# A change to a kernel

A Trainium2 kernel in raw Bass. Each change is traced through the code before it is run; then its result is given, and at the end why.

## The inputs

From the reference program:

~~~python
kernel_name = 'mk_flamingo_gated_d1_seqx_r8_8b3bd0'
~~~

The reference program's inputs, by name, type and shape:

~~~text
x: float32 [2, 256, 256]
ctx_512: float32 [2, 512, 64]
g_xattn: float32 [1]
g_ffn: float32 [1]
L0_xattn_Wq: float32 [256, 256]
L0_xattn_Wkv_expand: float32 [512, 64]
L0_xattn_Wout: float32 [256, 256]
L0_ffn_router_weight: float32 [64, 256]
L0_ffn_gate_up_proj: float32 [64, 256, 192]
L0_ffn_down_proj: float32 [64, 96, 256]
~~~

## The kernel

This version passes the check below. Parts that the changes do not touch are left out, as marked.

~~~python
from contextlib import ExitStack
import concourse.bass as bass
from concourse import mybir
ALU = mybir.AluOpType
ACT = mybir.ActivationFunctionType
AX = mybir.AxisListType
F32 = mybir.dt.float32
BF16 = mybir.dt.bfloat16
F32R = mybir.dt.float32r
U32 = mybir.dt.uint32
P = 128
B, S, H = 2, 256, 256
NH, HD, L = 16, 16, 64
E, I, TOPK, CAP = 64, 96, 8, 128
TILES = B * S // P
QT = S // P
KC = H // P
HP = 32
GROUPS = NH * HD // P
RESERVED = 32
HEADS = B * NH
# ... lines 22 to 67 stand in the diff
            return stack.enter_context(nc.sbuf_tensor(name, shape, dt))
# ... lines 69 to 76 stand in the diff
        xn = sb("xn", [P, TILES, H])
        ident = sb("ident", [P, P])
        mask = sb("mask", [P, 3 * P])
        slot1 = sb("slot1", [P, P], BF16)
        earlier = sb("earlier", [P, P], BF16)
        ones = sb("ones", [P, P], BF16)
        tokens = sb("tokens", [P, TILES * P])
        ids = sb("ids", [P, TILES, E, IDS], BF16)
        gates = sb("gates", [P, 2])
        head_rows = sb("head_rows", [P, P // HD])
        tgates = sb("tgates", [P, 2])
        eps = sb("eps", [P, 1])
        stats = sb("stats", [P, TILES, 6])
        mv = sb("mv", [P, TILES, 2])
        std = sb("std", [P, TILES])
        rstd = sb("rstd", [P, TILES])
        rmin = sb("rmin", [P, HEADS, QT])
        rsum = sb("rsum", [P, HEADS, QT])
        rrec = sb("rrec", [P, HEADS, QT])
        place1 = sb("place1", [P, TILES, E])
        slot_token = sb("slot_token", [P, E], U32)
        slot_weight = sb("slot_weight", [P, E])
        row8 = sb("row8", [P, ROWS], U32)
        router_sb = sb("router_sb", [E, H])
        rT = sb("rT", [P, KC, E])
        expert_far = sb("expert_far", [P, EARLY])
        xe = sb("xe", [P, XE_RING, H])
# ... lines 104 to 118 stand in the diff
                a = tensor[0:parts, used[0]:used[0] + n]
                used[0] += n
                assert used[0] <= words
                return a if dt == F32 else a.bitcast(dt)
            return take
        take = carver(gate_w[:, RESERVED:E, :].rearrange("p e n -> p (e n)"), (E - RESERVED) * KC * 2 * I)
# ... lines 125 to 127 left out
        xnT = take(KC * B * S).rearrange("p (k t) -> p k t", k=KC)
        take = carver(xe[:].rearrange("p r n -> p (r n)"), XE_RING * H)
        wqT = take(KC * H).rearrange("p (k n) -> p k n", k=KC)
        ctxT = take(B * S, parts=L)
        take = carver(work, WORK)
        wq_sb = take(KC * H).rearrange("p (o i) -> p o i", o=KC)
# ... lines 134 to 141 left out
        take = carver(work, WORK)
# ... lines 143 to 145 left out
        take = carver(work, WORK)
        attT = take(4 * S).rearrange("p (g t) -> p g t", g=4)
        xn2T = [take(KC * P).rearrange("p (k t) -> p k t", k=KC) for _ in range(2)]
        take = carver(work, WORK)
        onehot = [take(TILES * P // 2, BF16).rearrange("p (t s) -> p t s", t=TILES) for _ in range(2)]
        y_sb = [take(H) for _ in range(Y_RING)]
        xeT = [take(KC * P).rearrange("p (k t) -> p k t", k=KC) for _ in range(2)]
        sil = [take(I) for _ in range(2)]
        hid = [take(I) for _ in range(2)]
        hT = [take(P, parts=I) for _ in range(2)]
        take(2816 - 2688)
        rp = take(TILES * E).rearrange("p (t e) -> p t e", t=TILES)
        rp2 = take(TILES * E).rearrange("p (t e) -> p t e", t=TILES)
        rrest = take(TILES * E).rearrange("p (t e) -> p t e", t=TILES)
        rselb = take(TILES * E // 2, BF16).rearrange("p (t e) -> p t e", t=TILES)
        top = take(TILES * TOPK).rearrange("p (t k) -> p t k", t=TILES)
        rstat = take(4 * TILES).rearrange("p (n t) -> p n t", n=4)
# ... lines 163 to 176 stand in the diff
        wout_padded = sem("wout_padded")
        xn_done, xnT_done = sem("xn_done"), sem("xnT_done")
        std_done, var_done = sem("std_done"), sem("var_done")
        k_mm, v_mm, v_done, q_mm, q_done = sem("k_mm"), sem("v_mm"), sem("v_done"), sem("q_mm"), sem("q_done")
        scored, masked, exped, probs_turned = (sem(n) for n in ("scored", "masked", "exped", "probs_turned"))
        inverted, scaled = sem("inverted"), sem("scaled")
        probT_act, probT_dve, pv_done = (sem(n) for n in ("probT_act", "probT_dve", "pv_done"))
        attT_done, projected, x1_done = (sem(n) for n in ("attT_done", "projected", "x1_done"))
        tanh_done, xn2_done, xn2_stored = sem("tanh_done"), sem("xn2_done"), sem("xn2_stored")
        xn2_turned, xn2T_done, logits_done = sem("xn2_turned"), sem("xn2T_done"), sem("logits_done")
        shifted, routed, selected, counted, placed = (
# ... lines 188 to 201 stand in the diff
        n_consts = [0]
        x_tiles = x.rearrange("b (t p) h -> p (b t) h", p=P)
        out_tiles = out.rearrange("b (t p) h -> p (b t) h", p=P)
        block = stack.enter_context(nc.Block())
        @block.sync
        def _(sp):
            sp.dma_start(x_sb[:], x_tiles).then_inc(x_in, 16)
            sp.dma_start(wkv_sb, wkv.rearrange("(r p) l -> p r l", p=P)).then_inc(wkv_in, 16)
            for b in range(B):
                sp.dma_start(ctx_sb[:, QT * b:QT * b + QT, :],
                             ctx_kv[b, 0:S, :].rearrange("(t p) l -> p t l", p=P)).then_inc(ctx_in, 16)
            sp.dma_start(wq_sb, wq.rearrange("(o p) i -> p o i", p=P)).then_inc(wq_in, 16)
            sp.dma_start(gates[:, 0:1], g_xattn.partition_broadcast(P)).then_inc(gates_in, 16)
            sp.dma_start(gates[:, 1:2], g_ffn.partition_broadcast(P)).then_inc(gates_in, 16)
            sp.dma_start(wout_sb[:], wout.rearrange("(o p) i -> p o i", p=P)).then_inc(wout_in, 16)
            sp.dma_start(router_sb[:], router).then_inc(router_in, 16)
            def load_gate(e, signal):
                sp.dma_start(gate_w[:, e:e + CHUNK, :],
                             gate_up[e:e + CHUNK].rearrange("e (p c) f -> p e (c f)", c=KC)).then_inc(signal, 16)
            for e in range(0, E, CHUNK):
                if e < RESERVED:
# ... lines 223 to 244 stand in the diff
                n_consts[0] += 1
                ins.then_inc(consts, 1)
            pool.memset(ident[:], 0.0).then_inc(ident_built, 1)
            pool.wait_ge(ident_built, 1)
            pool.affine_select(out=ident[:], in_=ident[:], compare_op=ALU.not_equal, fill=1.0, base=0,
                               pattern=[[-1, P]], channel_multiplier=1).then_inc(ident_built, 1)
            pool.memset(head_rows[:], 1.0).then_inc(heads_built, 1)
            pool.wait_ge(heads_built, 1)
            pool.affine_select(out=head_rows[:], in_=head_rows[:], compare_op=ALU.is_ge, fill=0.0, base=0,
                               pattern=[[-HD, P // HD]], channel_multiplier=1).then_inc(heads_built, 1)
            pool.wait_ge(heads_built, 2)
            pool.affine_select(out=head_rows[:], in_=head_rows[:], compare_op=ALU.is_ge, fill=0.0, base=HD - 1,
                               pattern=[[HD, P // HD]], channel_multiplier=-1).then_inc(heads_built, 1)
# ... lines 258 to 272 left out
                                     pattern=[[1, P]], channel_multiplier=-1))
            def count_up(out, pattern, base, per_partition):
                const(pool.iota(out, pattern=pattern, base=base, channel_multiplier=per_partition,
                                allow_small_or_imprecise_dtypes=True))
            count_up(slot1[:], [[1, P]], 1, 0)
# ... lines 278 to 330 stand in the diff
                for src, d in pairs:
                    k, m = src.shape
                    last = nc.tensor.transpose(d, src, ident[0:k, 0:k])
                last.then_inc(signal, 1)
            pe.wait_ge(ident_built, 2)
# ... lines 336 to 340 left out
            turn_blocks([(wq_sb[:, o, k * P:k * P + P], bank[0][:, (k * KC + o) * P:(k * KC + o + 1) * P])
                         for k in range(KC) for o in range(KC)], turned)
# ... lines 343 to 349 left out
            for t in range(TILES):
                last = nc.tensor.matmul(bank[t // 2][:, (t % 2) * H:(t % 2) * H + H], ctxT[:, t * P:t * P + P], wvT,
                                        start=True, stop=True)
                if t % 2:
                    last.then_inc(v_mm, 1)
# ... lines 355 to 359 left out
            pe.wait_ge(wout_padded, KC)
# ... lines 361 to 364 left out
            pe.wait_ge(xnT_done, KC)
            for g in range(GROUPS):
                for k in range(KC):
                    last = nc.tensor.matmul(bank[6 + g][:], wqT[:, k, g * P:g * P + P], xnT[:, k, :],
                                            start=(k == 0), stop=(k == KC - 1))
                last.then_inc(q_mm, 1)
            pe.wait_ge(woT_done, KC)
            pe.wait_ge(k_act, NH // 2)
            pe.wait_ge(k_dve, NH // 2)
# ... lines 374 to 384 left out
            def turn_probs(n):
# ... lines 386 to 388 left out
                for c in range(3):
                    last = nc.tensor.transpose(bank[4 + n % 2][:, c * P:c * P + P],
                                               score[n % SCORES][:, c * P:c * P + P], ident[:])
                last.then_inc(probs_turned, 1)
            def turn_of(group):
                return group + (group > QT * 2)
            def values(n):
# ... lines 396 to 405 left out
                rows = slice(HP * j, HP * j + HP)
                pt = probT[n % 2]
                nc.tensor.matmul(o[rows, 0:S], v_sb[:, QT * b, h, :], pt[:, 0:2 * P], start=True, stop=False,
                                 skip_group_check=True)
                nc.tensor.matmul(o[rows, P:S], v_sb[:, QT * b + 1, h, :], pt[:, 2 * P:3 * P], start=False,
                                 stop=True, skip_group_check=True).then_inc(pv_done, 1)
            def project(b):
                pe.wait_ge(attT_done, 4 * (b + 1))
                for qt in range(QT):
                    for g in range(4):
                        last = nc.tensor.matmul(bank[7][:, qt * H:qt * H + H], attT[:, g, qt * P:qt * P + P],
                                                woT[:, g, :], start=(g == 0), stop=(g == 3))
                last.then_inc(projected, 1)
# ... lines 419 to 429 left out
            pe.wait_ge(masked, 2 * HEADS)
            for t in range(TILES):
                pe.wait_ge(xn2_done, t + 1)
                turn_blocks([(xn[:, t, k * P:k * P + P], bank[t][:, k * P:k * P + P]) for k in range(KC)],
                            xn2_turned)
            for t in range(TILES):
                pe.wait_ge(xn2T_done, t + 1)
                for k in range(KC):
                    last = nc.tensor.matmul(bank[6][:, t * E:t * E + E], xn2T[t % 2][:, k, :], rT[:, k, :],
                                            start=(k == 0), stop=(k == KC - 1))
                last.then_inc(logits_done, 1)
            pe.wait_ge(selected, 1)
            for t in range(TILES):
                for q in range(t + 1):
                    last = nc.tensor.matmul(bank[7][:, t * E:t * E + E], earlier[:] if q == t else ones[:],
                                            rselb[:, q, :], start=(q == 0), stop=(q == t))
# ... lines 446 to 511 stand in the diff
            act.wait_ge(turned, 2)
            copy(ctxT, bank[2][0:L, :]).then_inc(ctxT_done, 1)
            act.wait_ge(eps_built, 1)
            act.wait_ge(var_done, 1)
            nc.scalar.activation(std[:], mv[:, :, 1], ACT.Sqrt, bias=eps[:]).then_inc(std_done, 1)
            act.wait_ge(heads_built, 3)
            act.wait_ge(k_mm, 2)
            for h in range(NH // 2, NH):
                nc.scalar.activation(kT[:, h, :], bank[5][:], ACT.Copy,
                                     scale=head_rows[:, h % (P // HD):h % (P // HD) + 1]).then_inc(k_act, 1)
            act.wait_ge(turned, 4)
            copy(rT[:].rearrange("p k n -> p (k n)"), bank[3][:, 0:KC * E]).then_inc(rT_done, 1)
            act.wait_ge(v_mm, 2)
            copy(v_sb[:, QT:2 * QT, :, 0:HD],
                 bank[1][:].rearrange("p (t h d) -> p t h d", t=QT, d=HD)).then_inc(v_done, 1)
            act.wait_ge(turned, 6)
            copy(xnT[:, 1, :], bank[3][:]).then_inc(xnT_done, 1)
            for o in range(KC):
                act.wait_ge(turned, 7 + o)
                copy(woT[:, :, o * P:o * P + P], bank[o][:].rearrange("p (g n) -> p g n", g=4)).then_inc(woT_done, 1)
            act.wait_ge(q_mm, 2)
            copy(qT[:, 1, :], bank[7][:]).then_inc(q_done, 1)
            act.wait_ge(gates_in, 32)
            nc.scalar.activation(tgates[:], gates[:], ACT.Tanh).then_inc(tanh_done, 1)
            for i in range(HEADS + 5):
                if i < HEADS:
                    for qt in range(QT):
                        act.wait_ge(masked, 2 * i + qt + 1)
                        part = score[i % SCORES][:, 0:P] if qt == 0 else score[i % SCORES][:, P:3 * P]
# ... lines 541 to 543 left out
                if 0 <= n < HEADS and n % 2 == 0:
                    act.wait_ge(probs_turned, n + 1)
                    if n >= 2:
                        act.wait_ge(pv_done, n - 1)
                    copy(probT[0], bank[4][:, 0:3 * P]).then_inc(probT_act, 1)
                if i >= 8 and i % 4 == 0:
                    group = i // 4 - 2
                    act.wait_ge(pv_done, 4 * group + 4)
# ... lines 552 to 554 left out
                    copy(attT[:, group % 4, :], bank[6 + turn % 2][:, 0:S]).then_inc(attT_done, 1)
            act.wait_ge(var_done, 2)
            nc.scalar.activation(std[:], mv[:, :, 1], ACT.Sqrt, bias=eps[:]).then_inc(std_done, 1)
            for t in range(TILES):
                act.wait_ge(xn2_turned, t + 1)
                if t >= 2:
                    act.wait_ge(logits_done, t - 1)
# ... lines 562 to 593 stand in the diff
            steps = [0]
            def then(ins):
                steps[0] += 1
                ins.then_inc(dve_step, 1)
                dve.wait_ge(dve_step, steps[0])
            dve.wait_ge(x_in, 16)
            for t in range(TILES):
                then(v.bn_stats(stats[:, t, :], x_sb[:, t, :]))
            for t in range(TILES):
                last = v.bn_aggr(mv[:, t, :], stats[:, t, :])
            last.then_inc(var_done, 1)
            dve.wait_ge(turned, 1)
            v.tensor_copy(wkT, bank[1][0:L, 0:H]).then_inc(wkvT_done, 1)
            v.tensor_copy(wvT, bank[1][0:L, H:2 * H]).then_inc(wkvT_done, 1)
            dve.wait_ge(std_done, 1)
            then(v.reciprocal(rstd[:], std[:]))
            for t in range(TILES):
                v.tensor_scalar(xn[:, t, :], x_sb[:, t, :], mv[:, t, 0:1], rstd[:, t:t + 1],
                                ALU.subtract, ALU.mult).then_inc(xn_done, 1)
            dve.wait_ge(turned, 3)
            v.tensor_scalar(wqT.rearrange("p k n -> p (k n)"), bank[0][:], -float(HD) ** -0.5, None,
                            ALU.mult).then_inc(wqT_done, 1)
            dve.wait_ge(heads_built, 3)
            dve.wait_ge(k_mm, 1)
            for h in range(NH // 2):
                v.tensor_scalar(kT[:, h, :], bank[4][:], head_rows[:, h:h + 1], None, ALU.mult).then_inc(k_dve, 1)
# ... lines 620 to 626 left out
            def mask_scores(n):
# ... lines 628 to 630 left out
                for qt, cols in enumerate((slice(0, P), slice(P, 3 * P))):
                    v.tensor_tensor_reduce(score[n % SCORES][:, cols], bank[n % 4][:, cols], mask[:, cols], 1.0, BIG,
                                           ALU.add, ALU.min, rmin[:, n, qt:qt + 1]).then_inc(masked, 1)
            def residual(b):
                dve.wait_ge(projected, b + 1)
                for qt in range(QT):
                    t = QT * b + qt
                    v.scalar_tensor_tensor(out=x_sb[:, t, :], in0=bank[7][:, qt * H:qt * H + H],
                                           scalar=tgates[:, 0:1], in1=x_sb[:, t, :],
                                           op0=ALU.mult, op1=ALU.add).then_inc(x1_done, 1)
                for qt in range(QT):
                    t = QT * b + qt
                    dve.wait_ge(x1_done, t + 1)
                    last = v.bn_stats(stats[:, t, :], x_sb[:, t, :])
                then(last)
                for qt in range(QT):
                    t = QT * b + qt
                    last = v.bn_aggr(mv[:, t, :], stats[:, t, :])
                if b == B - 1:
                    last.then_inc(var_done, 1)
            dve.wait_ge(tanh_done, 1)
            dve.wait_ge(consts, n_consts[0])
            for i in range(HEADS + 3):
# ... lines 654 to 660 left out
                if 0 <= n < HEADS and n % 2 == 1:
                    dve.wait_ge(probs_turned, n + 1)
                    if n >= 2:
                        dve.wait_ge(pv_done, n - 1)
# ... lines 665 to 670 left out
            for t in range(TILES):
                v.tensor_scalar(xn[:, t, :], x_sb[:, t, :], mv[:, t, 0:1], rstd[:, t:t + 1],
                                ALU.subtract, ALU.mult).then_inc(xn2_done, 1)
# ... lines 674 to 683 left out
            for t in range(TILES):
                last = v.max(top[:, t, :], rp[:, t, :])
            then(last)
            for t in range(TILES):
                last = v.match_replace(rp2[:, t, :], top[:, t, :], rp[:, t, :], -1.0)
# ... lines 689 to 695 left out
            then(v.tensor_tensor(rrest, rp, ids[:, :, :, 2], ALU.subtract))
            then(v.tensor_copy(ids[:, :, :, 3], rrest))
            v.tensor_tensor(ids[:, :, :, 4], rrest, ids[:, :, :, 3], ALU.subtract)
            dve.wait_ge(counted, 1)
            before = bank[7][:, 0:TILES * E].rearrange("p (t e) -> p t e", t=TILES)
            then(v.scalar_tensor_tensor(out=place1[:], in0=before, scalar=1.0, in1=rselb, op0=ALU.add, op1=ALU.mult))
            def find_rows():
                early = before[:, :, 0:EARLY]
                v.scalar_tensor_tensor(out=valid, in0=early, scalar=float(CAP), in1=rselb[:, :, 0:EARLY],
                                       op0=ALU.is_lt, op1=ALU.mult)
                then(v.scalar_tensor_tensor(out=far, in0=early, scalar=-1.0,
                                            in1=expert_far[:].unsqueeze(1).broadcast_to([P, TILES, EARLY]),
                                            op0=ALU.mult, op1=ALU.add))
                then(v.tensor_tensor(far, far, valid, ALU.mult))
# ... lines 710 to 781 stand in the diff
_OUTS = [((B, S, H), 'float32')]
def kernel(**inputs):
    import numpy as _np
    import concourse.bacc as _bacc
# ... lines 786 to 789 left out
    for name in _INS:
        a = _np.ascontiguousarray(inputs[name])
        arrays[f"in_{name}_dram"] = a
        args.append(nc.dram_tensor(f"in_{name}_dram", a.shape, _mybir.dt.from_np(a.dtype), kind="ExternalInput").ap())
# ... lines 794 to 800 left out
~~~

## The check

Each version is built for the chip and then run in the instruction-level simulator with its race detector on. The run must end, and the outputs must be finite and agree with the reference within bounds. A version can fail by a data race, a semaphore race, a deadlock, NaN or inf, wrong values, a read of memory that it has not written, or a refusal by the build. The simulator fills memory that was never written with NaN and refuses most reads of bytes that still belong to an earlier tile.

## Change 1, to the kernel above

~~~diff
--- before.py
+++ after.py
@@ -22,46 +22,23 @@
 EPS = 1e-5
 BIG = 1e30
 WORK = 4352
-FAR = 16384
-NO_TOKEN = 1024
 IDS = 5
 XE_RING = Y_RING = 4
-UNROLL = 4
-LOOKAHEAD = 8
-EARLY = 40
+XE_SEMS = 8
+XE_FIRST = 12
+EARLY = 46
+NO_TOKEN = TILES * P
+NO_ROW = EARLY * CAP
 CHUNK = 4
 SCORES = 4
 ROWS = TILES * TOPK
-ADDS_FROM = EARLY + 4
-TWO_ADDS_FROM = 56
-class Expert:
-    def __init__(self, i, u):
-        self.i, self.slot = i + u // UNROLL, u % UNROLL
-        self.e = self.i * UNROLL + self.slot
-        self.static = isinstance(self.i, int)
-    def plus(self, d):
-        return Expert(self.i, self.slot + d)
-    def from_(self, first):
-        return not self.static or self.e >= first
-    def exists(self):
-        return not self.static or 0 <= self.e < E
-def pipeline(eng, step, before_reserved=lambda: None):
-    for s in range(-LOOKAHEAD, UNROLL):
-        step(Expert(0, s), False)
-    with eng.Fori(1, RESERVED // UNROLL) as i:
-        for u in range(UNROLL):
-            step(Expert(i, u), False)
-    before_reserved()
-    with eng.Fori(RESERVED // UNROLL, EARLY // UNROLL) as i:
-        for u in range(UNROLL):
-            step(Expert(i, u), False)
-    for s in range(EARLY, EARLY + 2 * UNROLL):
-        step(Expert(0, s), True)
-    with eng.Fori(EARLY // UNROLL + 2, (E - LOOKAHEAD) // UNROLL) as i:
-        for u in range(UNROLL):
-            step(Expert(i, u), True)
-    for s in range(E - LOOKAHEAD, E + 3):
-        step(Expert(0, s), True)
+FIRST_SLOTS = 4
+def slots_until(s):
+    if s < -1:
+        return FIRST_SLOTS
+    return min(E, FIRST_SLOTS + 2 + s + (s + 1) // 3)
+def slots_of(s):
+    return range(slots_until(s - 1), slots_until(s))
 def flamingo_moe(nc, x, ctx_kv, g_xattn, g_ffn, wq, wkv, wout, router, gate_up, down, out):
     with ExitStack() as stack:
         def sb(name, shape, dt=F32):
@@ -69,8 +46,8 @@
         def sem(name):
             return stack.enter_context(nc.semaphore(name))
         bank = [stack.enter_context(nc.psum_tensor(f"bank{i}", [P, 512], F32)) for i in range(8)]
-        xn2_dram = nc.dram_tensor("xn2_dram", (TILES * P, H), F32, kind="Internal").ap()
-        ye_dram = nc.dram_tensor("ye_dram", (EARLY * CAP, H), F32, kind="Internal").ap()
+        xn2_dram = nc.dram_tensor("xn2_dram", (TILES * P + 1, H), F32, kind="Internal").ap()
+        ye_dram = nc.dram_tensor("ye_dram", (EARLY * CAP + 1, H), F32, kind="Internal").ap()
         gate_w = sb("gate_w", [P, E, KC * 2 * I])
         down_w = sb("down_w", [I, E, H])
         x_sb = sb("x_sb", [P, TILES, H])
@@ -104,15 +81,8 @@
         scatter = sb("scatter", [P, TILES * P], F32R)
         y_high = sb("y_high", [P, H], F32R)
         y_low = sb("y_low", [P, H], F32R)
+        zero_row = sb("zero_row", [1, H])
         work = sb("work", [P, WORK])
-        def carver(tensor, words):
-            used = [0]
-            def take(n, dt=F32, parts=P):
-                a = tensor[0:parts, used[0]:used[0] + n]
-                used[0] += n
-                assert used[0] <= words
-                return a if dt == F32 else a.bitcast(dt)
-            return take
         def carver(tensor, words):
             used = [0]
             def take(n, dt=F32, parts=P):
@@ -163,14 +133,26 @@
         valid = take(TILES * EARLY).rearrange("p (t e) -> p t e", t=TILES)
         far = take(TILES * EARLY).rearrange("p (t e) -> p t e", t=TILES)
         far8 = take(ROWS).rearrange("p (t k) -> p t k", t=TILES)
-        C_EXPERTS = -(-ROWS * H // (KC * 2 * I))
-        c_sb = gate_w[:, 0:C_EXPERTS, :].rearrange("p e n -> p (e n)")[:, 0:ROWS * H].rearrange(
-            "p (r n) -> p r n", r=ROWS)
+        take = carver(work, WORK)
+        take(TILES * P)
+        out_t = take(KC * TILES * P).rearrange("p (k t) -> p k t", k=KC)
+        used_gates = gate_w[:].rearrange("p e n -> p (e n)")
+        def used_up(word):
+            return (word - 1) // (KC * 2 * I) + 1
+        def xe_of(e):
+            if e < XE_FIRST:
+                slot = e % XE_SEMS
+                return (xe[:, slot, :] if slot < XE_RING else xn[:, slot - XE_RING, :]), 0
+            at = (e - XE_FIRST) * H
+            return used_gates[:, at:at + H], used_up(at + H)
+        def c_of(n):
+            at = (E - XE_FIRST + n) * H
+            return used_gates[:, at:at + H], used_up(at + H)
         x_in, wq_in, ctx_in, wkv_in, wout_in, router_in, gates_in = (
             sem(n) for n in ("x_in", "wq_in", "ctx_in", "wkv_in", "wout_in", "router_in", "gates_in"))
         gate_w_in, gate_w_late_in, down_w_in = sem("gate_w_in"), sem("gate_w_late_in"), sem("down_w_in")
         ident_built, eps_built, v_padded, consts = sem("ident_built"), sem("eps_built"), sem("v_padded"), sem("consts")
-        heads_built, k_act, k_dve, xe_cleared = sem("heads_built"), sem("k_act"), sem("k_dve"), sem("xe_cleared")
+        heads_built, k_act, k_dve = sem("heads_built"), sem("k_act"), sem("k_dve")
         turned = sem("turned")
         wqT_done, wkvT_done, ctxT_done, woT_done, rT_done = (
             sem(n) for n in ("wqT_done", "wkvT_done", "ctxT_done", "woT_done", "rT_done"))
@@ -188,14 +170,15 @@
             sem(n) for n in ("shifted", "routed", "selected", "counted", "placed"))
         onehot_done, slots_mm, slots_done, rows_ready = (
             sem(n) for n in ("onehot_done", "slots_mm", "slots_done", "rows_ready"))
-        xe_in = [sem(f"xe_in{i}") for i in range(XE_RING)]
+        xe_in = [sem(f"xe_in{i}") for i in range(XE_SEMS)]
         xe_turned, xeT_done, gu_mm, silu_done, hid_done, hid_turned, hT_done, y_mm, y_done = (
             sem(n) for n in ("xe_turned", "xeT_done", "gu_mm", "silu_done", "hid_done", "hid_turned",
                              "hT_done", "y_mm", "y_done"))
         y_out = [sem(f"y_out{i}") for i in range(Y_RING)]
         y_high_done, y_low_done, scatter_done, scattered = (
             sem(n) for n in ("y_high_done", "y_low_done", "scatter_done", "scattered"))
-        c_cleared = sem("c_cleared")
+        zero_built, zero_stored = sem("zero_built"), sem("zero_stored")
+        out_t0_done, out_t1_done, out_turned = sem("out_t0_done"), sem("out_t1_done"), sem("out_turned")
         c_in = [sem(f"c_in{i}") for i in range(TILES)]
         added, out_done, stored = sem("added"), sem("out_done"), sem("stored")
         dve_step = sem("dve_step")
@@ -223,22 +206,25 @@
                     load_gate(e, gate_w_in)
                 sp.dma_start(down_w[:, e:e + CHUNK, :],
                              down[e:e + CHUNK].rearrange("e i h -> i e h")).then_inc(down_w_in, 16)
+            sp.wait_ge(zero_built, 1)
+            sp.dma_start(xn2_dram[NO_TOKEN:NO_TOKEN + 1, :], zero_row[:]).then_inc(zero_stored, 16)
+            sp.dma_start(ye_dram[NO_ROW:NO_ROW + 1, :], zero_row[:]).then_inc(zero_stored, 16)
             sp.wait_ge(pv_done, HEADS)
             for t in range(TILES):
                 sp.wait_ge(xn2_done, t + 1)
                 sp.dma_start(xn2_dram[t * P:t * P + P, :], xn[:, t, :]).then_inc(xn2_stored, 16)
-            for e in range(RESERVED, E, CHUNK):
-                load_gate(e, gate_w_late_in)
-            with sp.Fori(0, EARLY // UNROLL) as i:
-                for u in range(UNROLL):
-                    e = Expert(i, u)
-                    sp.wait_ge(y_done, e.e + 1)
-                    sp.dma_start(ye_dram.rearrange("(e s) h -> s e h", s=CAP)[:, bass.ds(e.e, 1), :]
-                                 .rearrange("s a h -> s (a h)"), y_sb[u]).then_inc(y_out[u], 16)
+            late = RESERVED
+            for e in range(EARLY):
+                sp.wait_ge(y_done, e + 1)
+                sp.dma_start(ye_dram[e * CAP:e * CAP + CAP, :], y_sb[e % Y_RING]).then_inc(y_out[e % Y_RING], 16)
+                if e % 2 == 0 and late < E:
+                    load_gate(late, gate_w_late_in)
+                    late += CHUNK
             for t in range(TILES):
                 sp.wait_ge(out_done, t + 1)
                 sp.dma_start(out_tiles[:, t, :], xn[:, t, :]).then_inc(stored, 16)
             sp.wait_ge(stored, 16 * TILES)
+            sp.wait_ge(gate_w_late_in, 16 * ((E - RESERVED) // CHUNK))
         @block.gpsimd
         def _(pool):
             def const(ins):
@@ -278,53 +264,42 @@
             count_up(ids[:, :, :, 0], [[0, TILES], [0, E]], 0, 1)
             count_up(ids[:, :, :, 1], [[P, TILES], [0, E]], -NO_TOKEN, 0)
             count_up(tokens[:], [[1, TILES * P]], 0, 0)
-            count_up(expert_far[:], [[-CAP, EARLY]], FAR, 0)
+            count_up(expert_far[:], [[-CAP, EARLY]], NO_ROW, 0)
+            pool.memset(zero_row[:], 0.0).then_inc(zero_built, 1)
             for n in range(HEADS):
                 pool.wait_ge(inverted, n + 1)
                 for qt, cols in enumerate((slice(0, P), slice(P, 3 * P))):
                     part = score[n % SCORES][:, cols]
                     pool.tensor_scalar(part, part, rrec[:, n, qt:qt + 1], 1.0, ALU.mult, ALU.mult).then_inc(scaled, 1)
-            pool.wait_ge(pv_done, HEADS)
-            pool.memset(xe[:], 0.0).then_inc(xe_cleared, 1)
-            pool.wait_ge(xe_cleared, 1)
+            pool.wait_ge(zero_stored, 32)
             pool.wait_ge(xn2_stored, 16 * TILES)
-            last_token, last_row = pool.to_reg(TILES * P - 1), pool.to_reg(EARLY * CAP - 1)
-            def gather_tokens(e):
+            last_token, last_row = pool.to_reg(NO_TOKEN), pool.to_reg(NO_ROW)
+            for e in range(E):
+                rows, free_after = xe_of(e)
                 pool.wait_ge(slots_done, e + 1)
-                if e >= XE_RING:
-                    pool.wait_ge(xe_turned, e - XE_RING + 1)
+                if e >= XE_SEMS:
+                    pool.wait_ge(xe_in[e % XE_SEMS], 16 * (e // XE_SEMS))
+                if XE_SEMS <= e < XE_FIRST:
+                    pool.wait_ge(xe_turned, e - XE_SEMS + 1)
+                if free_after:
+                    pool.wait_ge(gu_mm, free_after)
                 pool.indirect_dma_start(
-                    out=xe[:, e % XE_RING, :], out_offset=None, in_=xn2_dram,
+                    out=rows, out_offset=None, in_=xn2_dram,
                     in_offset=bass.IndirectOffsetOnAxis(ap=slot_token[:, e:e + 1], axis=0),
-                    bounds_check=last_token, oob_is_err=False).then_inc(xe_in[e % XE_RING], 16)
-            def gather_rows(c):
-                if c == 0:
-                    for r in range(Y_RING):
-                        pool.wait_ge(y_out[r], 16 * (EARLY // Y_RING))
-                    pool.wait_ge(rows_ready, 1)
-                    pool.wait_ge(c_cleared, ROWS)
+                    bounds_check=last_token, oob_is_err=False).then_inc(xe_in[e % XE_SEMS], 16)
+            for r in range(Y_RING):
+                pool.wait_ge(y_out[r], 16 * len(range(r, EARLY, Y_RING)))
+            pool.wait_ge(rows_ready, 1)
+            for c in range(ROWS):
                 t, k = c % TILES, c // TILES
+                rows, free_after = c_of(c)
+                pool.wait_ge(gu_mm, free_after)
                 if k:
                     pool.wait_ge(c_in[t], 16 * k)
                 pool.indirect_dma_start(
-                    out=c_sb[:, c, :], out_offset=None, in_=ye_dram,
+                    out=rows, out_offset=None, in_=ye_dram,
                     in_offset=bass.IndirectOffsetOnAxis(ap=row8[:, t * TOPK + k:t * TOPK + k + 1], axis=0),
                     bounds_check=last_row, oob_is_err=False).then_inc(c_in[t], 16)
-            clear_from = EARLY - ROWS // 2 + 2
-            c = 0
-            for e in range(E):
-                gather_tokens(e)
-                if 0 <= e - clear_from < ROWS // 2:
-                    pool.wait_ge(gu_mm, C_EXPERTS)
-                    for n in (2 * (e - clear_from), 2 * (e - clear_from) + 1):
-                        pool.memset(c_sb[:, n, :], 0.0).then_inc(c_cleared, 1)
-                if e >= EARLY + 5:
-                    for _ in range(1 + (e % 3 == 0)):
-                        gather_rows(c)
-                        c += 1
-            while c < ROWS:
-                gather_rows(c)
-                c += 1
         @block.tensor
         def _(pe):
             def turn_blocks(pairs, signal):
@@ -446,66 +421,82 @@
             last.then_inc(counted, 1)
             pe.wait_ge(gate_w_in, 16 * (RESERVED // CHUNK))
             pe.wait_ge(down_w_in, 16 * (E // CHUNK))
-            def step(s, late_part):
-                a = s.plus(LOOKAHEAD - 1)
-                if a.exists():
-                    pe.wait_ge(onehot_done, a.e + 1)
-                    if a.from_(1):
-                        pe.wait_ge(slots_done, a.e)
-                    for t in range(TILES):
-                        last = nc.tensor.matmul(bank[0][:, 0:IDS], onehot[a.slot % 2][:, t, :],
-                                                ids[:, t, bass.ds(a.e, 1), :].rearrange("p a n -> p (a n)"),
-                                                start=(t == 0), stop=(t == TILES - 1))
-                    last.then_inc(slots_mm, 1)
-                a = s.plus(1)
-                if a.exists():
-                    pe.wait_ge(xe_in[a.slot], a.i * 16 + 16)
-                    if a.from_(1):
-                        pe.wait_ge(xeT_done, a.e)
-                    rows = xe[:, a.slot, :].rearrange("s (p c) -> s c p", c=KC)
-                    for c in range(KC):
-                        last = nc.tensor.transpose(bank[1][:, c * P:c * P + P], rows[:, c, :], ident[:])
-                    last.then_inc(xe_turned, 1)
-                a = s
-                if a.exists():
-                    pe.wait_ge(xeT_done, a.e + 1)
-                    if a.from_(2):
-                        pe.wait_ge(hid_done, a.e - 1)
-                    w = gate_w[:, bass.ds(a.e, 1), :].rearrange("p a n -> p (a n)")
-                    for c in range(KC):
-                        last = nc.tensor.matmul(bank[3 + a.slot % 2][:, 0:2 * I], xeT[a.slot % 2][:, c, :],
-                                                w[:, c * 2 * I:(c + 1) * 2 * I], start=(c == 0), stop=(c == KC - 1))
-                    last.then_inc(gu_mm, 1)
-                a = s.plus(-3)
-                if late_part and a.exists() and a.from_(EARLY):
-                    pe.wait_ge(scatter_done, a.e - (EARLY - 1))
-                    pe.wait_ge(y_low_done, a.e - (EARLY - 1))
-                    first, final = a.static and a.e == EARLY, a.static and a.e == E - 1
-                    if first:
-                        pe.wait_ge(rows_ready, 1)
-                    for t in range(TILES):
-                        for part in (y_high, y_low):
-                            last = nc.tensor.matmul(bank[6 + t // 2][:, (t % 2) * H:(t % 2) * H + H],
-                                                    scatter[:, t * P:t * P + P], part[:],
-                                                    start=first and t % 2 == 0 and part is y_high,
-                                                    stop=final and part is y_low, skip_group_check=True)
-                    last.then_inc(scattered, 1)
-                a = s.plus(-2)
-                if a.exists():
-                    pe.wait_ge(hT_done, a.e + 1)
-                    if late_part and a.from_(EARLY + 1):
-                        pe.wait_ge(y_low_done, a.e - EARLY)
-                    elif a.from_(1):
-                        pe.wait_ge(y_done, a.e)
-                    w = down_w[:, bass.ds(a.e, 1), :].rearrange("p a n -> p (a n)")
-                    nc.tensor.matmul(bank[2][:, 0:H], hT[a.slot % 2], w, start=True, stop=True).then_inc(y_mm, 1)
-                a = s.plus(-1)
-                if a.exists():
-                    pe.wait_ge(hid_done, a.e + 1)
-                    if a.from_(1):
-                        pe.wait_ge(hT_done, a.e)
-                    nc.tensor.transpose(bank[5][0:I, 0:P], hid[a.slot % 2], ident[:]).then_inc(hid_turned, 1)
-            pipeline(pe, step, lambda: pe.wait_ge(gate_w_late_in, 16 * ((E - RESERVED) // CHUNK)))
+            def find_slots(e):
+                pe.wait_ge(onehot_done, e + 1)
+                if e:
+                    pe.wait_ge(slots_done, e)
+                for t in range(TILES):
+                    last = nc.tensor.matmul(bank[0][:, 0:IDS], onehot[e % 2][:, t, :], ids[:, t, e, :],
+                                            start=(t == 0), stop=(t == TILES - 1))
+                last.then_inc(slots_mm, 1)
+            def turn_rows(e):
+                pe.wait_ge(xe_in[e % XE_SEMS], 16 * (e // XE_SEMS) + 16)
+                if e:
+                    pe.wait_ge(xeT_done, e)
+                rows = xe_of(e)[0].rearrange("s (p c) -> s c p", c=KC)
+                for c in range(KC):
+                    last = nc.tensor.transpose(bank[1][:, c * P:c * P + P], rows[:, c, :], ident[:])
+                last.then_inc(xe_turned, 1)
+            def gate_up_of(e):
+                if e == RESERVED:
+                    pe.wait_ge(gate_w_late_in, 16 * ((E - RESERVED) // CHUNK))
+                pe.wait_ge(xeT_done, e + 1)
+                if e >= 2:
+                    pe.wait_ge(hid_done, e - 1)
+                for c in range(KC):
+                    last = nc.tensor.matmul(bank[3 + e % 2][:, 0:2 * I], xeT[e % 2][:, c, :],
+                                            gate_w[:, e, c * 2 * I:(c + 1) * 2 * I], start=(c == 0), stop=(c == KC - 1))
+                last.then_inc(gu_mm, 1)
+            def scatter_late(e):
+                pe.wait_ge(scatter_done, e - EARLY + 1)
+                pe.wait_ge(y_high_done, e - EARLY + 1)
+                pe.wait_ge(y_low_done, e - EARLY + 1)
+                if e == EARLY:
+                    pe.wait_ge(rows_ready, 1)
+                for k in range(KC):
+                    for part in (y_high, y_low):
+                        last = nc.tensor.matmul(bank[6 + k][:], part[:, k * P:k * P + P], scatter[:],
+                                                start=(e == EARLY and part is y_high),
+                                                stop=(e == E - 1 and part is y_low))
+                last.then_inc(scattered, 1)
+            def down_of(e):
+                pe.wait_ge(hT_done, e + 1)
+                if e > EARLY:
+                    pe.wait_ge(y_high_done, e - EARLY)
+                    pe.wait_ge(y_low_done, e - EARLY)
+                elif e:
+                    pe.wait_ge(y_done, e)
+                nc.tensor.matmul(bank[2][:, 0:H], hT[e % 2], down_w[:, e, :], start=True, stop=True).then_inc(y_mm, 1)
+            def turn_hidden(e):
+                pe.wait_ge(hid_done, e + 1)
+                if e:
+                    pe.wait_ge(hT_done, e)
+                nc.tensor.transpose(bank[5][0:I, 0:P], hid[e % 2], ident[:]).then_inc(hid_turned, 1)
+            for e in range(FIRST_SLOTS):
+                find_slots(e)
+            for s in range(-1, E + 3):
+                found = list(slots_of(s))
+                if found:
+                    find_slots(found[0])
+                if s + 1 < E:
+                    turn_rows(s + 1)
+                if 0 <= s < E:
+                    gate_up_of(s)
+                if found[1:]:
+                    find_slots(found[1])
+                if EARLY <= s - 3:
+                    scatter_late(s - 3)
+                if 0 <= s - 2 < E:
+                    down_of(s - 2)
+                if 0 <= s - 1 < E:
+                    turn_hidden(s - 1)
+            for t in range(TILES):
+                pe.wait_ge(out_t0_done, t // 2 + 1)
+                pe.wait_ge(out_t1_done, t // 2 + 1)
+                for k in range(KC):
+                    last = nc.tensor.transpose(bank[(0, 1, 3, 4)[t]][:, k * P:k * P + P],
+                                               out_t[:, k, t * P:t * P + P], ident[:])
+                last.then_inc(out_turned, 1)
         @block.scalar
         def _(act):
             copy = nc.scalar.copy
@@ -562,32 +553,44 @@
                 copy(xn2T[t % 2].rearrange("p k t -> p (k t)"), bank[t][:, 0:KC * P]).then_inc(xn2T_done, 1)
             act.wait_ge(shifted, 1)
             nc.scalar.activation(rp, rp, ACT.Exp).then_inc(routed, 1)
-            def step(s, late_part):
-                a = s
-                if a.exists():
-                    act.wait_ge(gu_mm, a.e + 1)
-                    if a.from_(2):
-                        act.wait_ge(hid_done, a.e - 1)
-                    nc.scalar.activation(sil[a.slot % 2], bank[3 + a.slot % 2][:, 0:I], ACT.Silu).then_inc(silu_done, 1)
-                a = s.plus(-2)
-                if a.exists():
-                    act.wait_ge(y_mm, a.e + 1)
-                    w = slot_weight[:, bass.ds(a.e, 1)]
-                    if late_part and a.from_(EARLY):
-                        if a.from_(EARLY + 1):
-                            act.wait_ge(scattered, a.e - EARLY)
-                        nc.scalar.activation(y_high[:], bank[2][:, 0:H], ACT.Copy, scale=w).then_inc(y_high_done, 1)
+            for s in range(-1, E + 3):
+                if s + 1 < E:
+                    e = s + 1
+                    act.wait_ge(xe_turned, e + 1)
+                    if e >= 2:
+                        act.wait_ge(gu_mm, e - 1)
+                    copy(xeT[e % 2].rearrange("p k t -> p (k t)"), bank[1][:, 0:KC * P]).then_inc(xeT_done, 1)
+                if 0 <= s < E:
+                    e = s
+                    act.wait_ge(gu_mm, e + 1)
+                    if e >= 2:
+                        act.wait_ge(hid_done, e - 1)
+                    nc.scalar.activation(sil[e % 2], bank[3 + e % 2][:, 0:I], ACT.Silu).then_inc(silu_done, 1)
+                if 0 <= s - 2 < E:
+                    e = s - 2
+                    act.wait_ge(y_mm, e + 1)
+                    if e >= EARLY:
+                        if e > EARLY:
+                            act.wait_ge(scattered, e - EARLY)
+                        nc.scalar.activation(y_high[:], bank[2][:, 0:H], ACT.Copy,
+                                             scale=slot_weight[:, e:e + 1]).then_inc(y_high_done, 1)
                     else:
-                        if a.from_(Y_RING):
-                            act.wait_ge(y_out[a.slot], a.i * 16)
-                        nc.scalar.activation(y_sb[a.slot], bank[2][:, 0:H], ACT.Copy, scale=w).then_inc(y_done, 1)
-                a = s.plus(-1)
-                if a.exists():
-                    act.wait_ge(hid_turned, a.e + 1)
-                    if a.from_(2):
-                        act.wait_ge(y_mm, a.e - 1)
-                    copy(hT[a.slot % 2], bank[5][0:I, 0:P]).then_inc(hT_done, 1)
-            pipeline(act, step)
+                        if e >= Y_RING:
+                            act.wait_ge(y_out[e % Y_RING], 16 * (e // Y_RING))
+                        nc.scalar.activation(y_sb[e % Y_RING], bank[2][:, 0:H], ACT.Copy,
+                                             scale=slot_weight[:, e:e + 1]).then_inc(y_done, 1)
+                if 0 <= s - 1 < E:
+                    e = s - 1
+                    act.wait_ge(hid_turned, e + 1)
+                    if e >= 2:
+                        act.wait_ge(y_mm, e - 1)
+                    copy(hT[e % 2], bank[5][0:I, 0:P]).then_inc(hT_done, 1)
+            for r in range(Y_RING):
+                act.wait_ge(y_out[r], 16 * len(range(r, EARLY, Y_RING)))
+            act.wait_ge(scattered, E - EARLY)
+            for half in range(2):
+                cols = slice(half * 2 * P, half * 2 * P + 2 * P)
+                copy(out_t[:, 0, cols], bank[6][:, cols]).then_inc(out_t0_done, 1)
         @block.vector
         def _(dve):
             v = nc.vector
@@ -710,72 +713,78 @@
                 for t in range(TILES):
                     last = v.max(far8[:, t, :], far[:, t, :])
                 then(last)
-                v.tensor_scalar(row8[:], far8.rearrange("p t k -> p (t k)"), -1.0, float(FAR),
+                v.tensor_scalar(row8[:], far8.rearrange("p t k -> p (t k)"), -1.0, float(NO_ROW),
                                 ALU.mult, ALU.add).then_inc(rows_ready, 1)
             def add_rows(c):
-                dve.wait_ge(c_in[c.slot], c.i * 16 + 16)
-                if c.from_(TILES):
-                    dve.wait_ge(added, c.e - (TILES - 1))
-                v.tensor_tensor(x_sb[:, c.slot, :], x_sb[:, c.slot, :],
-                                c_sb[:, bass.ds(c.e, 1), :].rearrange("p a n -> p (a n)"), ALU.add).then_inc(added, 1)
-            def step(s, late_part):
-                a = s.plus(LOOKAHEAD)
-                if a.exists():
-                    if a.from_(2):
-                        dve.wait_ge(slots_mm, a.e - 1)
-                    for t in range(TILES):
-                        last = v.tensor_scalar(onehot[a.slot % 2][:, t, :], slot1[:],
-                                               place1[:].rearrange("p t e -> p (t e)")[:, bass.ds(a.e + t * E, 1)],
-                                               None, ALU.is_equal)
-                    last.then_inc(onehot_done, 1)
-                a = s.plus(LOOKAHEAD - 1)
-                if a.exists():
-                    dve.wait_ge(slots_mm, a.e + 1)
-                    v.tensor_scalar(slot_token[:, bass.ds(a.e, 1)], bank[0][:, 0:1], float(NO_TOKEN),
-                                    bank[0][:, 1:2], ALU.add, ALU.add)
-                    v.tensor_reduce(slot_weight[:, bass.ds(a.e, 1)], bank[0][:, 2:IDS], AX.X,
-                                    ALU.add).then_inc(slots_done, 1)
-                if s.static and s.e == -2:
+                t, k = c % TILES, c // TILES
+                dve.wait_ge(c_in[t], 16 * k + 16)
+                if k:
+                    dve.wait_ge(added, c - (TILES - 1))
+                v.tensor_tensor(x_sb[:, t, :], x_sb[:, t, :], c_of(c)[0], ALU.add).then_inc(added, 1)
+            def mark_slots(e):
+                if e >= 2:
+                    dve.wait_ge(slots_mm, e - 1)
+                v.tensor_tensor(onehot[e % 2], slot1[:].unsqueeze(1).broadcast_to([P, TILES, P]),
+                                place1[:, :, e:e + 1].broadcast_to([P, TILES, P]),
+                                ALU.is_equal).then_inc(onehot_done, 1)
+            def read_slots(e):
+                dve.wait_ge(slots_mm, e + 1)
+                v.tensor_scalar(slot_token[:, e:e + 1], bank[0][:, 0:1], float(NO_TOKEN),
+                                bank[0][:, 1:2], ALU.add, ALU.add)
+                v.tensor_reduce(slot_weight[:, e:e + 1], bank[0][:, 2:IDS], AX.X, ALU.add).then_inc(slots_done, 1)
+            rows_added = 0
+            for e in range(FIRST_SLOTS):
+                mark_slots(e)
+                if e:
+                    read_slots(e - 1)
+            for e in slots_of(-1):
+                mark_slots(e)
+            read_slots(FIRST_SLOTS - 1)
+            for s in range(-1, E + 3):
+                found, ahead = list(slots_of(s)), list(slots_of(s + 1))
+                if found:
+                    read_slots(found[0])
+                if ahead:
+                    mark_slots(ahead[0])
+                if s == 2:
                     find_rows()
-                a = s.plus(1)
-                if a.exists():
-                    dve.wait_ge(xe_turned, a.e + 1)
-                    if a.from_(2):
-                        dve.wait_ge(gu_mm, a.e - 1)
-                    v.tensor_copy(xeT[a.slot % 2].rearrange("p k t -> p (k t)"),
-                                  bank[1][:, 0:KC * P]).then_inc(xeT_done, 1)
-                a = s
-                if a.exists():
-                    dve.wait_ge(silu_done, a.e + 1)
-                    if a.from_(2):
-                        dve.wait_ge(hid_turned, a.e - 1)
-                    v.tensor_tensor(hid[a.slot % 2], sil[a.slot % 2], bank[3 + a.slot % 2][:, I:2 * I],
-                                    ALU.mult).then_inc(hid_done, 1)
-                a = s.plus(-2)
-                if late_part and a.exists() and a.from_(EARLY):
-                    if a.from_(EARLY + 1):
-                        dve.wait_ge(scattered, a.e - EARLY)
-                    v.tensor_scalar(scatter[:], tokens[:], slot_token[:, bass.ds(a.e, 1)], None,
+                if 0 <= s < E:
+                    e = s
+                    dve.wait_ge(silu_done, e + 1)
+                    if e >= 2:
+                        dve.wait_ge(hid_turned, e - 1)
+                    v.tensor_tensor(hid[e % 2], sil[e % 2], bank[3 + e % 2][:, I:2 * I], ALU.mult).then_inc(hid_done, 1)
+                if found[1:]:
+                    read_slots(found[1])
+                if ahead[1:]:
+                    mark_slots(ahead[1])
+                if EARLY <= s - 2 < E:
+                    e = s - 2
+                    if e > EARLY:
+                        dve.wait_ge(scattered, e - EARLY)
+                    v.tensor_scalar(scatter[:], tokens[:], slot_token[:, e:e + 1], None,
                                     ALU.is_equal).then_inc(scatter_done, 1)
-                    dve.wait_ge(y_high_done, a.e - (EARLY - 1))
-                    v.scalar_tensor_tensor(out=y_low[:], in0=bank[2][:, 0:H], scalar=slot_weight[:, bass.ds(a.e, 1)],
+                    dve.wait_ge(y_high_done, e - EARLY + 1)
+                    v.scalar_tensor_tensor(out=y_low[:], in0=bank[2][:, 0:H], scalar=slot_weight[:, e:e + 1],
                                            in1=y_high[:].bitcast(F32), op0=ALU.mult,
                                            op1=ALU.subtract).then_inc(y_low_done, 1)
-                if s.static and s.e < ADDS_FROM:
-                    return
-                if late_part:
-                    if s.static and s.e >= TWO_ADDS_FROM:
-                        c = TWO_ADDS_FROM - ADDS_FROM + 2 * (s.e - TWO_ADDS_FROM)
-                        for n in (c, c + 1):
-                            if n < ROWS:
-                                add_rows(Expert(0, n))
-                    else:
-                        add_rows(s.plus(-ADDS_FROM))
-            pipeline(dve, step)
+                due = 2 * (s - EARLY - 4) if s >= EARLY + 4 else 0
+                while rows_added < min(due, ROWS):
+                    add_rows(rows_added)
+                    rows_added += 1
+            while rows_added < ROWS:
+                add_rows(rows_added)
+                rows_added += 1
+            for r in range(Y_RING):
+                dve.wait_ge(y_out[r], 16 * len(range(r, EARLY, Y_RING)))
             dve.wait_ge(scattered, E - EARLY)
-            dve.wait_ge(added, ROWS)
-            for t in range(TILES):
-                v.tensor_tensor(xn[:, t, :], bank[6 + t // 2][:, (t % 2) * H:(t % 2) * H + H], x_sb[:, t, :],
+            for half in range(2):
+                cols = slice(half * 2 * P, half * 2 * P + 2 * P)
+                v.tensor_copy(out_t[:, 1, cols], bank[7][:, cols]).then_inc(out_t1_done, 1)
+            for t in range(TILES):
+                dve.wait_ge(out_turned, t + 1)
+                dve.wait_ge(added, ROWS)
+                v.tensor_tensor(xn[:, t, :], bank[(0, 1, 3, 4)[t]][:, 0:H], x_sb[:, t, :],
                                 ALU.add).then_inc(out_done, 1)
 _INS = ['x', 'ctx_512', 'g_xattn', 'g_ffn', 'L0_xattn_Wq', 'L0_xattn_Wkv_expand', 'L0_xattn_Wout',
         'L0_ffn_router_weight', 'L0_ffn_gate_up_proj', 'L0_ffn_down_proj']
~~~

### Trace

1. The diff in order:
   - Constants and helpers: EARLY goes 40 to 46, NO_TOKEN is 512, NO_ROW is 5888, and `Expert` and `pipeline` give way to `slots_until`.
   - DRAM: one extra row each on `xn2_dram` and `ye_dram`; new `zero_row`.
   - Views: `out_t` in `work`; `xe_of` and `c_of` place rows in `xe`, `xn` and used gate weights.
   - Semaphores: eight `xe_in`, `zero_built`, `zero_stored`, `out_t0_done`, `out_t1_done`, `out_turned`. `xe_cleared` and `c_cleared` go.
   - SP: zero-row stores; late gate loads spread between ye stores.
   - Pool: clears removed, gathers written inline.
   - PE: unrolled; late scatter has operands swapped; final transposes.
   - ACT: takes over the xeT copy and copies bank 6 at the end.
   - DVE: one-instruction one-hot, new add schedule, bank 7 copy, final adds.

2. Space. In bytes per partition: `gate_w` 98304, `down_w` 65536, `x_sb` and `xn` 8192, giving 172032. `ident` 512, `mask` 1536, the three bf16 squares 768, `tokens` 2048, `ids` 2560: 179456. Small tensors 212 plus `rmin`/`rsum`/`rrec` 768: 180436. `place1` 1024, slot arrays 512, `row8` 128, `router_sb` 1024, `rT` 512, `expert_far` 184: 183820. `xe` 4096, `scatter` 2048, y halves 2048, `zero_row` 1024, `work` 17408: 210444. The usable figure is about 212,800, so about 2,400 remain; padding over about forty tensors does not plausibly consume it.

3. `work` carving. onehot ends at 512 words, `y_sb` 1536, `xeT` 2048, `sil` 2240, `hid` 2432, `hT` 2688, the pad 2816, three routing arrays 3584, `rselb` 3712, `top` 3744, `rstat` 3760, `valid` 3944, `far` 4128, `far8` 4160: below 4352. `out_t` covers 512 to 1536, exactly `y_sb`.

4. Are cleared buffers still needed? An empty slot gives `slot_token` = 0 + 512 + 0, the zero row. `bounds_check=last_token` is 512, so each gather writes all 128 rows. `ids[...,1]` holds -512, -384, -256, -128, exact in bf16. For rows, `far` is 5888 - 128e - before; at e=45, before=127 it is 1, still positive. `row8` is 5888 - far, and far = 0 selects NO_ROW. Pool passes `pool.wait_ge(zero_stored, 32)` first, with just two DMAs on that semaphore. In the late scatter, token 512 matches none of 0 to 511.

5. Slot schedule. `slots_until`: s=-2 gives 4, -1 gives 5, 0 gives 6, 1 gives 7, 2 gives 9, 3 gives 10, 43 gives 63, 44 gives 64. No step finds over two, and two-slot steps never adjoin.
   - Prologue: DVE marks 0 to 4, reads 0 to 3. mark 4 needs `slots_mm` 3; PE's find 3 needs `slots_done` 3. No cycle.
   - s=2: PE finds 7, turns 3, multiplies 2, finds 8. DVE reads 7, marks 9 after `slots_mm` 8 (find 7), does `find_rows`, hid 2, reads 8. find 8 wants `onehot_done` 9, marked in DVE's step 1 after hid 1, which needs only PE's step 1.
   - Bank 0: find e waits `slots_done` e, so DVE's reading is over.

6. Can ACT's xeT copy jam against silu? At step s ACT wants `xe_turned` s+2; PE runs `turn_rows(s + 1)` before `gate_up_of(s)`, which wants `xeT_done` s+1 only, produced one step earlier. Reuse of `xeT[e % 2]` waits `gu_mm` e-1. Bank 1 reuse waits `xeT_done` e. No cycle.

7. Gather destinations. Experts 0 to 3 use `xe`, 4 to 7 use `xn`, 8 to 11 use `xe` after `xe_turned` e-7. `xn` is free after `xn2_stored` 64, and PE's transposes of it precede the logits on which slots depend. The dropped `pv_done` wait protected old contents of `xe`; a slot read lies downstream of all attention.
   - Expert 12: words 0 to 255, `gu_mm` 1. Expert 63: ends at 13312, `gu_mm` 35. Row 31: ends at 21504 = 56 × 384, `gu_mm` 56.
   - Could a late gate load land on a gathered row? Words from 12288 require `gu_mm` 33 or more, and PE's expert 32 passes `pe.wait_ge(gate_w_late_in, 128)` first. The eight loads go out at e = 0, 2, ..., 14, far before expert 32 is needed.

8. `xe_in` sharing. Gather e waits for 16·(e//8) before issuing, so only one DMA per semaphore is in flight and PE's 16·(e//8)+16 can be met only by its own gather. The Trainium skill's DMA page warns that two DMAs in flight on one semaphore can satisfy a wait early; this wait rules that out. `c_in[t]` follows the same scheme with 16k.

9. Early outputs. `y_sb[e % 4]` is rewritten after `y_out` 16·(e//4). Totals for 46 experts are 12, 12, 11, 11, equal to `len(range(r, EARLY, Y_RING))`. Pool waits on all four before reading `ye_dram`.

10. Late scatter. Output bank 6+k holds 128 channels × 512 tokens: 2 KiB, one bank. `start` is set for each k only at expert 46's y_high, and the bank holds one group, so the skill's PSUM rule that a first matmul clears the whole bank's written-bits harms nothing. Bank 7's earlier counts are read in `find_rows`, covered by `rows_ready`. At s=49 scatter 46 wants `scatter_done` 1 and both y halves; DVE and ACT make them at step 48 after down 46. down 47 waits `y_low_done` 1, so bank 2 is free. Both operands are F32R, written as such by ACT and DVE.

11. Row adds. At s=51 rows 0 and 1 need `gu_mm` 36 and all `y_out`, available since expert 45's store. At s=66 `due` is 32. `added` ≥ c-3 names the add four earlier, the same tile. All are behind PE's progress.

12. Ending. ACT and DVE both wait `scattered` 18 and all `y_out` before writing `out_t` over `y_sb`. Transposes go to banks 0, 1, 3, 4. Is any bank still being read? Bank 0's last read precedes gather 63, via `slots_done` 64; bank 1's precedes `xeT_done` 64; banks 3 and 4 are released by `hid_done` 64, waited in `turn_hidden(63)`. t=2 waits for both second halves. DVE waits `out_turned` t+1 and `added` 32 before overwriting `xn`; its gathered rows were turned long before.

13. New operands. `place1[:, :, e:e + 1].broadcast_to` gives three dims on VectorE with both inputs from partition 0. The final add takes one PSUM input. GpSimd touches no PSUM.

14. No fault was found. The riskiest access is gathering into used `gate_w` while late weights load; `pool.wait_ge(gu_mm, free_after)` together with PE's late-load wait closes it. Residual risk lies in tight SBUF space and unprinted lines. The forecast is a pass.

Verdict before the run: it passes the check (chance of passing: 85 in 100).

### Result

The version passed the check. It also gave the right result on a Trainium2 chip.

## Why change 1 passed

A near version failed with a semaphore race:

~~~text
SemaphoreRace: PE (I-2569) waits for semaphore $187 out_t_done >= 2, which can be met by DVE (I-4618) (incremented it to 1), DVE (I-4619) (incremented it to 2) and also by Activation (I-3582) (incremented it to 3), Activation (I-3583) (incremented it to 4): on hardware the wait may pass after either.
~~~

From that version to this one:

~~~diff
--- before.py
+++ after.py
@@ -179,5 +179,5 @@
             sem(n) for n in ("y_high_done", "y_low_done", "scatter_done", "scattered"))
         zero_built, zero_stored = sem("zero_built"), sem("zero_stored")
-        out_t_done, out_turned = sem("out_t_done"), sem("out_turned")
+        out_t0_done, out_t1_done, out_turned = sem("out_t0_done"), sem("out_t1_done"), sem("out_turned")
         c_in = [sem(f"c_in{i}") for i in range(TILES)]
         added, out_done, stored = sem("added"), sem("out_done"), sem("stored")
@@ -492,5 +492,6 @@
                     turn_hidden(s - 1)
             for t in range(TILES):
-                pe.wait_ge(out_t_done, 2 * (t // 2 + 1))
+                pe.wait_ge(out_t0_done, t // 2 + 1)
+                pe.wait_ge(out_t1_done, t // 2 + 1)
                 for k in range(KC):
                     last = nc.tensor.transpose(bank[(0, 1, 3, 4)[t]][:, k * P:k * P + P],
@@ -590,5 +591,5 @@
             for half in range(2):
                 cols = slice(half * 2 * P, half * 2 * P + 2 * P)
-                copy(out_t[:, 0, cols], bank[6][:, cols]).then_inc(out_t_done, 1)
+                copy(out_t[:, 0, cols], bank[6][:, cols]).then_inc(out_t0_done, 1)
         @block.vector
         def _(dve):
@@ -780,5 +781,5 @@
             for half in range(2):
                 cols = slice(half * 2 * P, half * 2 * P + 2 * P)
-                v.tensor_copy(out_t[:, 1, cols], bank[7][:, cols]).then_inc(out_t_done, 1)
+                v.tensor_copy(out_t[:, 1, cols], bank[7][:, cols]).then_inc(out_t1_done, 1)
             for t in range(TILES):
                 dve.wait_ge(out_turned, t + 1)
~~~

The final transposes could most easily have broken the version. `out_t` is filled by two engines: ACT copies bank 6 into `out_t[:, 0, cols]` and DVE copies bank 7 into `out_t[:, 1, cols]`, one half each time. PE needs both engines' first halves for t = 0 and 1, and both second halves for t = 2 and 3.

In the near version all four copies incremented `out_t_done`, and PE waited for `2 * (t // 2 + 1)`, so 2 first. The message shows DVE (I-4618, I-4619) able to bring it to 2 alone, with ACT's I-3582 and I-3583 raising it to 3 and 4. PE could then transpose `out_t[:, 0, ...]` before ACT had written it. Nothing orders the two engines' copies with each other.

The message shows the rule: an increment that a wait does not count, but that could help meet it in place of one it counts, must be ordered after the wait or after the increments that the wait counts. Here each count has one writer: `pe.wait_ge(out_t0_done, t // 2 + 1)` counts ACT's copies only, `pe.wait_ge(out_t1_done, t // 2 + 1)` DVE's only. Value 1 means that engine's first half, value 2 its second.

ACT and DVE also each wait for `scattered` and every `y_out` before writing over `y_sb`, so the `out_t` bytes are free.

The trace in hindsight. The forecast was right. Step 12 reaches the place, noting that "t=2 waits for both second halves", but does not say why two semaphores are needed; steps 8 and 9 treat shared counts for DMAs only.

Step 5's "Prologue: DVE marks 0 to 4, reads 0 to 3. mark 4 needs `slots_mm` 3" is right, and its claim that two-slot steps never adjoin (s = 2, 5, ...) also holds. Step 7's "ends at 21504 = 56 × 384" recounts: (52 + 31 + 1) × 256 = 21504. Step 9's 12, 12, 11, 11 is right.



Step 2 rested on unprinted padding; the build passing settles that space doubt. Step 14 named the gathers into `gate_w` as riskiest, not the `out_t` handoff.

To carry over. When a new buffer is filled by two engines and read by a third, check that every increment a wait does not count, but that could help meet it in place of one it counts, is ordered after the wait or after the increments it counts; one semaphore per writing engine is a simple way to keep the other engine's increments out of the count.
